# A change to a kernel

A Trainium2 kernel in raw Bass. Each change is traced through the code before it is run; then its result is given, and at the end why.

## The inputs

The reference program's inputs, by name, type and shape:

~~~text
x: float32 [2, 1024, 256]
ctx_1024: float32 [2, 77, 256]
fside_1x16xSxS2_0: float32 [1, 16, 1024, 77]
mask_Bx1x1xS2_ff0: float32 [2, 1, 1, 77]
L0_attn_Wq: float32 [256, 256]
L0_attn_Wk: float32 [256, 256]
L0_attn_Wv: float32 [256, 256]
L0_attn_Wff: float32 [256, 256]
L0_attn_bff: float32 [256]
L0_xattn_Wq: float32 [256, 1024]
L0_xattn_Wk: float32 [256, 1024]
L0_xattn_Wv: float32 [256, 1024]
L0_xattn_Wo: float32 [1024, 256]
L0_xattn_bo: float32 [256]
L0_ffn_ln_g: float32 [256]
L0_ffn_ln_b: float32 [256]
L0_ffn_attn_w: float32 [256, 256]
L0_ffn_attn_b: float32 [256]
L0_ffn_gate_w: float32 [256, 8]
L0_ffn_w1: float32 [8, 256, 1024]
L0_ffn_b1: float32 [8, 1024]
L0_ffn_w2: float32 [8, 1024, 256]
L0_ffn_b2: float32 [8, 256]
L0_ffn_next_w: float32 [256, 256]
L0_ffn_next_b: float32 [256]
L1_attn_adj_rows: int32 [32768]
L1_attn_adj_cols: int32 [32768]
L1_attn_adj_vals: float32 [32768]
L1_attn_wq: float32 [256, 64]
L1_attn_wk: float32 [256, 64]
L1_attn_wv_w: float32 [256, 256]
L1_attn_wv_b: float32 [256]
L1_attn_qkv_w: float32 [256, 1536]
L1_attn_out_w: float32 [512, 256]
L1_attn_out_b: float32 [256]
L1_attn_conv_w: float32 [8, 1, 33, 1]
L1_xattn_Wq: float32 [256, 1024]
L1_xattn_Wk: float32 [256, 1024]
L1_xattn_Wv: float32 [256, 1024]
L1_xattn_Wo: float32 [1024, 256]
L1_ffn_Wg: float32 [8, 256, 256]
L1_ffn_Wu: float32 [8, 256, 256]
L1_ffn_Wd: float32 [8, 256, 256]
L1_ffn_Wr: float32 [256, 8]
L1_ffn_temperature: float32 [1]
~~~

## The kernel

This version passes the check below. Parts that the changes do not touch are left out, as marked.

~~~python
import math
from contextlib import ExitStack
import numpy as np
import concourse.bass as bass
from concourse import mybir
F32 = mybir.dt.float32
F32R = mybir.dt.float32r
BF16 = mybir.dt.bfloat16
I32 = mybir.dt.int32
ALU = mybir.AluOpType
ACT = mybir.ActivationFunctionType
AX = mybir.AxisListType.X
# ... lines 13 to 27 left out
    def wait_ge(self, signal, n):
        self.wait_value(signal, signal.base + n * signal.step)
# ... lines 30 to 33 left out
    def step(self, ins, signal=None):
# ... lines 35 to 45 left out
        orders = [self.lasting() for _ in range(5)]
        self.pe, self.dve, self.act, self.pool, self.sp = [
            Engine(e, o) for e, o in zip((nc.tensor, nc.vector, nc.scalar, nc.gpsimd, nc.sync), orders)]
        self.orders = orders
# ... lines 50 to 86 left out
def mm(pe, o, l, r, first=True, last=True):
    return pe.e.matmul(o, l, r, start=first, stop=last, skip_group_check=True)
# ... lines 89 to 100 left out
def dma(q, o, i):
    return q.e.dma_start(raw(o), raw(i))
# ... lines 103 to 107 left out
class Edges:
# ... lines 109 to 169 left out
        ins = ts(v, self.PL[:, 2:3], self.PL[:, 0:1], 64.0, None, ALU.is_lt, None)
# ... lines 171 to 175 left out
        ins = ts(v, self.PL[:, 2:3], self.PL[:, 2:3], 2.0 ** 100, None, ALU.mult, None)
# ... lines 177 to 194 left out
        ins = ts(v, self.GP[:, 1:2], self.PL[:, 0:1], -log4, 95 * log4, ALU.mult, ALU.add)
# ... lines 196 to 242 left out
    def lot_dve(self, v, i):
        lot = slice(64 * i, 64 * i + 64)
# ... lines 245 to 290 left out
        ins = v.e.bn_stats(SA[:, i, 0:6], K.X[:, i, :])
    v.step(ins)
    for i in range(16):
        ins = v.e.bn_aggr(SA[:, i, 6:8], SA[:, i, 0:6])
# ... lines 295 to 302 left out
def stage_a(K, block):
    A, X, XT, ident, bank = K.A, K.X, K.XT, K.ident, K.bank
    pe, v, s, g, sp = K.pe, K.dve, K.act, K.pool, K.sp
# ... lines 306 to 315 left out
    HL = K.HL
# ... lines 317 to 321 left out
    WV = sb(c, "a_WV", [128, 2, 256])
# ... lines 323 to 334 left out
    m_in = [K.landing() for _ in range(2)]
# ... lines 336 to 344 left out
    ROOTS = (slice(0, 8), *(slice(t, t + 1) for t in range(8, 16)))
# ... lines 346 to 355 left out
        for kt in range(3):
# ... lines 357 to 359 left out
        for kt in range(3, 8):
# ... lines 361 to 376 left out
        for kt in range(8):
# ... lines 378 to 463 left out
    def tensor(_):
        free = {}
        def bank_free(bk):
            if bk in free:
                pe.wait_ge(*free[bk])
        for job in jobs:
            kind, *a = job
            bk = place.get(job)
            if kind == "xt":
                i, = a
                pe.wait_ge(ident_pool, 1)
                bank_free(bk)
# ... lines 476 to 478 left out
            elif kind == "prep":
                b, gi, half, which = a
                W = WP[which]
                src = slice(b * 1024 + half * 512, b * 1024 + half * 512 + 512)
                pe.wait_ge(wp_dve, which + 1)
                bank_free(bk)
# ... lines 485 to 488 left out
            elif kind == "prep_v":
                b, kt = a
                src = slice(b * 1024 + kt * 128, b * 1024 + kt * 128 + 128)
                pe.wait_ge(wv_in, 1)
                bank_free(bk)
# ... lines 494 to 497 left out
            elif kind == "ctx":
                b, = a
                pe.wait_ge(cx_in, 1)
                bank_free(bk)
# ... lines 502 to 505 left out
            elif kind == "edges":
                bank_free(bk)
                E.setup_pe(pe, ident[:, :], bank(bk))
                free[bk] = (E.vp_dve, 1)
            elif kind == "sums":
                bank_free(bk)
                E.sum_two_pe(pe, a[0], bank(bk))
                free[bk] = (E.part_act, a[0] + 1)
            elif kind == "s":
# ... lines 515 to 520 left out
                bank_free(bk)
                for e in range(2):
                    rows = slice(64 * e, 64 * e + 48)
                    ins = mm(pe, bank(bk + e), QS[k % 3][rows, cc, qh * 512 + qt * 128:qh * 512 + qt * 128 + 128],
                             KS[k % 3][rows, cc, 512 * kh:512 * kh + 512])
                ins.then_inc(*smax_pe.up())
                free[bk] = (smax_dve, nth[job])
            elif kind == "m":
                u, = a
                pe.wait_ge(mrow_dve, u + 1)
                bank_free(bk)
                pe.e.transpose(bank(bk)[0:16, 0:128], MM[:, :], ident[:, :]).then_inc(*mrow_pe.up())
                free[bk] = (mt_act, u + 1)
            elif kind == "st":
# ... lines 535 to 538 left out
                pe.wait_ge(m_in[u % 2], 2 * (u // 2 + 1))
                bank_free(bk)
                rows = slice(64 * e, 64 * e + 64)
                mm(pe, bank(bk), KS[k % 3][rows, cc, kt * 128:kt * 128 + 128],
                   QS[k % 3][rows, cc, qh * 512:qh * 512 + 512]).then_inc(*st_pe.up())
                free[bk] = (st_act, nth[job])
            elif kind == "pv":
# ... lines 546 to 549 left out
                if kt == 0:
                    bank_free(7)
# ... lines 552 to 557 left out
            elif job == ("scale", 15):
                pe.wait_ge(ou_act, 16)
                bank_free(bk)
# ... lines 561 to 563 left out
            elif kind == "out":
# ... lines 565 to 571 left out
                bank_free(bk)
# ... lines 573 to 576 left out
            elif kind == "turn":
                i, = a
                bank_free(bk)
# ... lines 580 to 582 left out
    def vector(_):
# ... lines 584 to 593 left out
        for job in jobs:
            kind, *a = job
            bk = place.get(job)
            if kind == "prep":
                b, gi, half, which = a
                H, L = HL[2 * which], HL[2 * which + 1]
                cols = slice(half * 512, half * 512 + 512)
# ... lines 601 to 603 left out
                tt(v, L[:, cols], bank(bk), H[:, cols].bitcast(F32), ALU.subtract).then_inc(*prep_dve.up())
# ... lines 605 to 630 left out
            elif kind == "scale" and a[0] == 15:
# ... lines 632 to 634 left out
                for h in range(2):
                    cols = slice(256 * h, 256 * h + 256)
                    ins = v.e.reciprocal(RB[1][:, cols], bank(bk)[:, cols])
                    v.step(ins, rb_dve)
                    tt(v, OT[:, 3, 512 + 256 * h:768 + 256 * h], OU[1][:, cols], RB[1][:, cols], ALU.mult).then_inc(
# ... lines 640 to 658 left out
    def stack(q, k, part):
# ... lines 660 to 664 left out
        S, parts = ((QS, (0, 1, 0)), (KS, (2, 2, 3)))[part % 2]
        e, r = divmod(part // 2, 3)
        rows = slice(64 * (k % 2) + 32 * e, 64 * (k % 2) + 32 * e + 32)
        dma(q, S[i][64 * e + 16 * r:64 * e + 16 * r + 16, :, :], HL[parts[r]][rows, :]).then_inc(*stack_in[i].up())
    def scalar(_):
        s.wait_ge(eps_pool, 1)
        for job in jobs:
# ... lines 672 to 681 left out
            elif kind == "prep":
                b, gi, half, which = a
                cols = slice(half * 512, half * 512 + 512)
# ... lines 685 to 687 left out
                s.e.copy(HL[2 * which][:, cols], bank(bk)).then_inc(*prep_act.up())
# ... lines 689 to 776 left out
    def sync(_):
# ... lines 778 to 791 left out
        for job in jobs:
# ... lines 793 to 816 left out
            elif kind == "m":
# ... lines 818 to 822 left out
                for e in range(2):
                    dma(sp, QS[(4 * b + g4) % 3][64 * e + 48:64 * e + 49, :, qh * 512:qh * 512 + 512],
                        mdram[u % 2][8 * e:8 * e + 8, :].rearrange("(o c t) q -> o c (t q)", o=1, c=2)).then_inc(
                        *m_in[u % 2].up())
# ... lines 827 to 860 left out
def stage_ctx(K, block, pre, scale, W, gate=None):
    A, X, XT, CT, bank = K.A, K.X, K.XT, K.CT, K.bank
    pe, v, s, g, sp = K.pe, K.dve, K.act, K.pool, K.sp
# ... lines 864 to 905 left out
    groups = [slice(0, 6), slice(6, 12), slice(12, 16)]
    thirds = [range(0, 3), range(3, 6), range(6, 8)]
    rows = [128] * 9 + [80]
# ... lines 909 to 998 left out
    def tensor(_):
        K.behind(pe)
        free = {}
        def bank_free(bk):
            for signal, n in free.get(bk, ()):
                pe.wait_ge(signal, n)
        for job in jobs:
            kind, *a = job
            bk = place.get(job)
            if kind in ("k", "vt"):
# ... lines 1009 to 1012 left out
                bank_free(bk)
# ... lines 1014 to 1019 left out
            elif kind == "wt":
                q, = a
                pe.wait_ge(W.wq_in, 2)
                bank_free(bk)
# ... lines 1024 to 1030 left out
            elif kind == "m":
# ... lines 1032 to 1035 left out
                for e in range(2):
                    bank_free(bk + e)
# ... lines 1038 to 1044 left out
            elif kind == "u":
# ... lines 1046 to 1048 left out
                for e in range(2):
                    bank_free(bk + e)
# ... lines 1051 to 1057 left out
            elif kind == "scores":
# ... lines 1059 to 1063 left out
                for bk, gr in enumerate(groups):
                    bank_free(bk)
# ... lines 1066 to 1071 left out
            elif kind in ("front", "lturn"):
                t, = a
                bank_free(7)
                gate.tensor(t, 7)
                free[7] = [(gate.xt_act, t + 1)]
            elif kind == "turn":
# ... lines 1078 to 1080 left out
                for q in range(3):
                    bk = 3 + q
                    bank_free(bk)
                    for j in range(4 if q < 2 else 2):
                        n = rows[4 * q + j]
# ... lines 1086 to 1089 left out
            elif kind == "out":
# ... lines 1091 to 1093 left out
                bank_free(6)
                for j in range(10):
                    ins = mm(pe, bank(6)[:, 0:256], PT[0:rows[j], i % 2, j, :], UO[i // 8][0:rows[j], j, :], j == 0, j == 9)
                ins.then_inc(*wo_pe.up())
                free[6] = [(y_dve, i + 1)]
            elif kind == "xt":
                i, = a
                bank_free(7)
# ... lines 1102 to 1119 left out
    def vector(_):
        K.behind(v)
        for job in jobs:
# ... lines 1123 to 1201 left out
            elif kind == "xt" and first:
                i, = a
                cols = slice(128 * i, 128 * i + 128)
                v.wait_ge(xt_act, i + 1)
                v.wait_ge(u_pe, 8)
                tt(v, K.fine[i // 8][:, :, 128 * (i % 8):128 * (i % 8) + 128], halves(bank(7)[:, 0:256]),
                   K.coarse[:, :, cols].bitcast(F32), ALU.subtract).then_inc(*xl_dve.up())
            elif kind == "norm":
                q, = a
                four = slice(4 * (q % 2), 4 * (q % 2) + 4)
# ... lines 1212 to 1216 left out
    def scalar(_):
        K.behind(s)
        for job in jobs:
# ... lines 1220 to 1283 left out
            elif kind == "root":
                q, = a
                four = slice(4 * (q % 2), 4 * (q % 2) + 4)
# ... lines 1287 to 1343 left out
def stage_c(K, block):
    A, X, XT, ident, bank = K.A, K.X, K.XT, K.ident, K.bank
    pe, v, s, g, sp = K.pe, K.dve, K.act, K.pool, K.sp
# ... lines 1347 to 1350 left out
    QH = [sb(c, f"c_QH{i}", [128, 512], F32R) for i in range(3)]
    QL = [sb(c, f"c_QL{i}", [128, 512], F32R) for i in range(3)]
    KH = [sb(c, f"c_KH{i}", [128, 1024], F32R) for i in range(2)]
    KL = [sb(c, f"c_KL{i}", [128, 1024], F32R) for i in range(2)]
    MR = [sb(c, f"c_MR{i}", [128, 512], F32R) for i in range(3)]
    ON = sb(c, "c_ON", [128, 128], F32R)
# ... lines 1357 to 1376 left out
    m_in = [K.landing() for _ in range(2)]
# ... lines 1378 to 1503 left out
            if t < 16:
                yield "out", t
                yield "send", 1
            if t < 17:
                yield "root", t - 8
                yield "norm", t - 1
            if t > 9:
                yield "turn", t - 2
    ROOTS = (slice(0, 8), *(slice(t, t + 1) for t in range(8, 16)))
    def turn_bank(t):
        return 7 if t < 8 else 6 + t % 2
    jobs = list(schedule())
    nth = numbered(jobs)
    def chained(w):
        return w + 1 - directs(w)
    def directs(w):
        return sum(map(direct, range(w + 1)))
    def added(t):
        w, n = divmod(t, 8)
        return (acc_dve, leads(w) + max(n, 1)) if n <= lead(w) else (acc_pool, 7 * w - leads(w) + n - lead(w))
    def tensor(_):
        K.behind(pe)
        free = {}
        def bank_free(bk):
            if bk in free:
                pe.wait_ge(*free[bk])
        def product(w, P, bk, src):
            b = P // 8
            pe.wait_ge(ws_dve, 2 * P + 2 - w)
            if b:
                pe.wait_ge(fine_in, 2 if P > 8 else 1)
            fine = WVF if P > 8 else WOF
            high, low = WS[w]
            parts = [(W, part, k) for k in range(2) for W, part in (
                (high, XH[k][:, src]), (low, XH[k][:, src]), (high, fine[:, k, src.start - 1024 * b:src.stop - 1024 * b]))]
            for q, (W, part, k) in enumerate(parts):
                ins = mm(pe, bank(bk), W[:, k, :], part, q == 0, q == 5)
            return ins
        for job in jobs:
            kind, *a = job
            if kind == "prep_k":
                P, half = a
                b, p = divmod(P, 8)
                bk = prep_bank(P, True)
                src = slice(b * 1024 + half * 512, b * 1024 + half * 512 + 512)
                bank_free(bk)
                product(1, P, bk, src).then_inc(*k_pe.up())
                free[bk] = (kl_dve, nth[job])
            elif kind == "prep_q":
                w, = a
                b, u = divmod(w, 16)
                p, qh = divmod(u, 2)
                bk = prep_bank(w // 2, False)
                src = slice(b * 1024 + qh * 512, b * 1024 + qh * 512 + 512)
                bank_free(bk)
                product(0, w // 2, bk, src).then_inc(*q_pe.up())
                free[bk] = (ql_dve, w + 1)
            elif kind == "s":
                w, j = a
                P = w // 2
                kh, qt = divmod(j, 4)
                pe.wait_ge(qh_act, w + 1)
                pe.wait_ge(kh_act, 2 * P + kh + 1)
                bank_free(0)
                for h in range(2):
                    rows = slice(64 * h, 64 * h + 64)
                    ins = mm(pe, bank(h), QH[w % 3][rows, qt * 128:qt * 128 + 128],
                             KH[P % 2][rows, 512 * kh:512 * kh + 512])
                ins.then_inc(*smax_pe.up())
                free[0] = (smax_dve, nth[job])
            elif kind == "m":
                w, = a
                pe.wait_ge(mrow_dve, w + 1)
                bank_free(7)
                pe.e.transpose(bank(7)[0:8, 0:128], MM[:, :], ident[:, :]).then_inc(*mrow_pe.up())
                free[7] = (mt_dve, w + 1)
            elif kind == "st":
                w, kt = a
                P, t = w // 2, 8 * w + kt
                bk = 2 + 2 * (t % 2)
# ... lines 1584 to 1598 stand in the diff
                w, kt = a
                b, u = divmod(w, 16)
                p, t = u // 2, 8 * w + kt
                pe.wait_ge(st_act, t + 2)
                pe.wait_ge(v_act, 8 * (b + 1))
                pe.wait_ge(v_dve, 8 * (b + 1))
                if kt == 0:
                    bank_free(6)
                for i in range(2):
                    for h in range(2):
                        ins = mm(pe, bank(6)[64 * h:64 * h + 64, :], VV[:, kt + i, 128 * p + 64 * h:128 * p + 64 * h + 64],
                                 PB[(t + i) % NP][:, h, :], kt + i == 0, kt + i == 7)
                ins.then_inc(*pv_pe.up())
                free[6] = (ou_act, w + 1)
            elif kind == "sum":
                w, = a
                pe.wait_ge(acc_dve, leads(w + 1))
                if lead(w) < 7:
                    pe.wait_ge(acc_pool, 7 * (w + 1) - leads(w + 1))
                bank_free(7)
                for h in range(2):
                    ins = mm(pe, bank(7)[64 * h:64 * h + 64, :], K.onesf[:, 0:64], AC[w % 2][:, h, :])
                ins.then_inc(*sum_pe.up())
                free[7] = (rb_dve, directs(w)) if direct(w) else (sr_act, chained(w))
            elif kind == "turn_x":
                b, kt = a
                bk = x_bank(b, kt)
                bank_free(bk)
                transposed(K, pe, X, 8 * b + kt, bk, xv_pe)
                free[bk] = (xv_act, nth[job])
            elif kind == "prep_v":
                b, kt = a
                xk = halves(K.LS[:, kt % 4, :])
                pe.wait_ge(xv_act, nth[job])
                for h in range(2):
                    bk = 2 + 2 * (kt % 2) + h
                    bank_free(bk)
                    mm(pe, bank(bk), xk[:, 0, :], W0.WV[:, 0, 512 * h:512 * h + 512], True, False)
                    mm(pe, bank(bk), xk[:, 1, :], W0.WV[:, 1, 512 * h:512 * h + 512], False, True).then_inc(*v_pe.up())
                    free[bk] = (v_dve if h else v_act, nth[job])
            elif kind == "out":
                t, = a
                bk = 2 + t % 4
                pe.wait_ge(ot_pool, 16 * (t // 8) + 15 + t % 8 // 4)
                pe.wait_ge(wo_in, 1)
                bank_free(bk)
                for p in range(8):
                    ins = mm(pe, bank(bk)[:, 0:256], OT[:, p, t % 8 * 128:t % 8 * 128 + 128], W0.WO[:, p, :], p == 0, p == 7)
                ins.then_inc(*wo_pe.up())
                free[bk] = (wo_dve, t + 1)
            elif kind == "turn":
                t, = a
                bk = turn_bank(t)
                bank_free(bk)
                pe.wait_ge(norm_done, t + 1)
                transposed(K, pe, X, t, bk, xt_pe)
                free[bk] = (xt_act, t + 1)
    def x_bank(b, kt):
        return (0 if b else 6) + kt % 2
    def prep_bank(P, key):
        return 7 if P or key else 6
    def weight(w, P, k):
        return (W0.WQ, W0.WK)[w][k][:, P % 8 * 128:P % 8 * 128 + 128]
    def vector(_):
        K.behind(v)
        for job in jobs:
            kind, *a = job
            if kind == "fine":
                P, w = a
                v.wait_ge(ws_act, 2 * P + 2 - w)
                for k in range(2):
                    ins = tt(v, WS[w][1][:, k, :], weight(w, P, k), WS[w][0][:, k, :].bitcast(F32), ALU.subtract)
                ins.then_inc(*ws_dve.up())
            elif kind == "prep_k":
                P, half = a
                cols = slice(half * 512, half * 512 + 512)
                v.wait_ge(kh_act, nth[job])
                tt(v, KL[P % 2][:, cols], bank(prep_bank(P, True)), KH[P % 2][:, cols].bitcast(F32), ALU.subtract).then_inc(*kl_dve.up())
            elif kind == "prep_q":
                w, = a
                v.wait_ge(qh_act, w + 1)
                tt(v, QL[w % 3][:, :], bank(prep_bank(w // 2, False)), QH[w % 3][:, :].bitcast(F32), ALU.subtract).then_inc(*ql_dve.up())
# ... lines 1681 to 1745 left out
    def scalar(_):
        K.behind(s)
        for job in jobs:
            kind, *a = job
            if kind == "coarse":
                P, w = a
                if P and w:
                    s.wait_ge(k_pe, 2 * P)
                elif P:
                    s.wait_ge(q_pe, 2 * P)
                if P % 8 == 1:
                    s.wait_ge(v_pe, 16 * (P // 8 + 1))
                for k in range(2):
                    ins = s.e.copy(WS[w][0][:, k, :], weight(w, P, k))
                ins.then_inc(*ws_act.up())
            elif kind == "prep_k":
                P, half = a
                cols = slice(half * 512, half * 512 + 512)
                s.wait_ge(k_pe, nth[job])
                if P > 1:
                    s.wait_ge(st_pe, 16 * (P - 1))
                s.e.copy(KH[P % 2][:, cols], bank(prep_bank(P, True))).then_inc(*kh_act.up())
            elif kind == "prep_q":
# ... lines 1769 to 1772 left out
                s.e.copy(QH[w % 3][:, :], bank(prep_bank(w // 2, False))).then_inc(*qh_act.up())
# ... lines 1774 to 1776 left out
                s.wait_ge(st_pe, t + 1)
                if t >= NP:
                    s.wait_ge(pv_pe, (t - NP) // 2 + 1)
                    s.wait_ge(*added(t - NP))
                s.e.activation(PB[t % NP][:, :, :].rearrange("p h n -> p (h n)"), bank(2 + 2 * (t % 2), 2), ACT.Exp,
                               scale=0.125).then_inc(*st_act.up())
            elif kind == "turn_ou":
                w, = a
                b, u = divmod(w, 16)
                p, qh = divmod(u, 2)
                s.wait_ge(pv_pe, 4 * (w + 1))
                if b:
                    s.wait_ge(wo_pe, 8)
                else:
                    s.wait_ge(K.fine_out, 1)
                s.e.copy(OT[:, p, qh * 512:qh * 512 + 512], bank(6)).then_inc(*ou_act.up())
            elif kind == "sum" and not direct(a[0]):
                w, = a
                s.wait_ge(sum_pe, w + 1)
                if chained(w) > 1:
                    s.wait_ge(s_out, 2 * (chained(w) - 1))
                s.e.copy(SR[:, :], bank(7)).then_inc(*sr_act.up())
            elif kind == "turn_x":
                b, kt = a
                s.wait_ge(xv_pe, nth[job])
                if kt < 4:
                    s.wait_ge(q_pe, 16 * b + 2)
                if nth[job] > 4:
                    s.wait_ge(v_pe, 2 * (nth[job] - 4))
                s.e.copy(halves(K.LS[:, kt % 4, :]), halves(bank(x_bank(b, kt))[:, 0:256])).then_inc(*xv_act.up())
            elif kind == "prep_v":
                b, kt = a
                s.wait_ge(v_pe, 2 * nth[job] - 1)
                if b:
                    s.wait_ge(pv_pe, 64)
                s.e.copy(VV[:, kt, 0:512], bank(2 + 2 * (kt % 2))).then_inc(*v_act.up())
            elif kind == "root":
                r, = a
                s.wait_ge(var_dve, r + 1)
                s.e.activation(K.SA[:, ROOTS[r], 9], K.SA[:, ROOTS[r], 7], ACT.Sqrt,
                               bias=K.epsc[:, 0:1]).then_inc(*sd_act.up())
            elif kind == "turn":
                t, = a
                s.wait_ge(xt_pe, t + 1)
                s.e.copy(XT[:, :, t * 128:t * 128 + 128], halves(bank(turn_bank(t))[:, 0:256])).then_inc(*xt_act.up())
    def gpsimd(_):
        K.behind(g)
        g.step(g.e.memset(ON[:, :].bitcast(F32), 1.0))
        for i in range(3):
            g.step(g.e.memset(MR[i][:, :].bitcast(F32), 0.0), fill_pool)
        for job in jobs:
            kind, *a = job
            if kind == "send":
                E.send(g, a[0])
            elif kind == "acc":
                w, kt = a
                t = 8 * w + kt
                g.wait_ge(st_act, t + 1)
                g.wait_ge(acc_dve, leads(w + 1))
                g.step(tt(g, AC[w % 2][:, :, :], AC[w % 2][:, :, :], PB[t % NP][:, :, :], ALU.add), acc_pool)
            elif kind == "scale":
                w, = a
                b, u = divmod(w, 16)
                p, qh = divmod(u, 2)
                ot = OT[:, p, qh * 512:qh * 512 + 512]
                if direct(w):
                    g.wait_ge(rb_dve, directs(w))
                else:
                    g.wait_ge(r_in, 2 * chained(w))
                g.wait_ge(ou_act, w + 1)
                g.step(tt(g, ot, ot, RB[w % 2][:, :], ALU.mult), ot_pool)
    def sync(_):
        K.behind(sp)
        for job in jobs:
            kind, *a = job
            if kind == "m":
                w, = a
                sp.wait_ge(mt_dve, w + 1)
                dma(sp, mdram[w % 2], MT[:, w % 2, :]).then_inc(*m_out[w % 2].up())
                sp.wait_ge(m_out[w % 2], w // 2 + 1)
# ... lines 1857 to 1864 stand in the diff
                n, = a
                if n == 3:
                    sp.wait_ge(q_pe, 32)
                    K.consts.load(sp, A)
                elif n == 1:
                    sp.wait_ge(q_pe, 18)
                    dma(sp, W0.WO, A["L0_xattn_Wo"].rearrange("(c p) n -> p c n", p=128)).then_inc(*wo_in.up())
                else:
                    sp.wait_ge(K.fine_out, 1)
                    if n:
                        sp.wait_ge(v_pe, 32)
                    else:
                        sp.wait_ge(q_pe, 16)
                    dma(sp, WVF if n else WOF, K.fdram).then_inc(*fine_in.up())
            elif kind == "spread":
                w, = a
                sp.wait_ge(sr_act, chained(w))
                for h in range(2):
                    dma(sp, sdram[h:h + 1, :], SR[64 * h:64 * h + 1, :]).then_inc(*s_out.up())
                sp.wait_ge(s_out, 2 * chained(w))
                if chained(w) > 1:
                    sp.wait_ge(rq_dve, chained(w) - 1)
                dma(sp, SQ[:, :], sdram.rearrange("h (p k) -> (h p) k", k=8)).then_inc(*s_in.up())
            elif kind == "recip":
                w, = a
                sp.wait_ge(rq_dve, chained(w))
                dma(sp, rdram, RQ[:, :]).then_inc(*r_out.up())
                sp.wait_ge(r_out, chained(w))
                if w > 1:
                    sp.wait_ge(ot_pool, w - 1)
                for h in range(2):
                    dma(sp, RB[w % 2][64 * h:64 * h + 64, :],
                        rdram[64 * h:64 * h + 64, :].rearrange("p k -> (p k)").rearrange("(o n) -> o n", o=1).broadcast_to(
                            [64, 512])).then_inc(*r_in.up())
    K.run(block, tensor, vector, scalar, gpsimd, sync)
    c.close()
def row(K, name, n=256):
    return K.A[name].rearrange("(o d) -> o d", o=1).broadcast_to([128, n])
class Consts:
    def __init__(self, K):
        self.CR = K.over("f_CR", "LS", 0, [84, 128], F32)
        self.AW = K.over("f_AW", "LS", 512, [128, 2, 256], F32)
        self.cr_in, self.aw_in = K.lasting(16), K.lasting(16)
    def load(self, sp, A):
        for place, name in ((slice(0, 64), "L0_ffn_b1"), (slice(64, 80), "L0_ffn_b2")):
            dma(sp, self.CR[place, :], A[name].rearrange("e (f p) -> (e f) p", p=128)).then_inc(*self.cr_in.up())
        for place, name in ((slice(80, 82), "L0_ffn_ln_g"), (slice(82, 84), "L0_ffn_ln_b")):
            dma(sp, self.CR[place, :], A[name].rearrange("(f p) -> f p", p=128)).then_inc(*self.cr_in.up())
        dma(sp, self.AW[:, :, :], A["L0_ffn_attn_w"].rearrange("(c p) n -> p c n", p=128)).then_inc(*self.aw_in.up())
def stage_f(K, block):
    A, X, XT, bank = K.A, K.X, K.XT, K.bank
    pe, v, s, g, sp = K.pe, K.dve, K.act, K.pool, K.sp
    c = ExitStack()
    sb = K.sb
    GT = sb(c, "f_GT", [128, 2, 2048])
    NW = sb(c, "f_NW", [128, 2, 256])
    AB = sb(c, "f_AB", [128, 256])
    NBB = sb(c, "f_NB", [128, 256])
    W1 = [sb(c, f"f_W1{i}", [128, 2, 1024]) for i in range(2)]
    W2 = [sb(c, f"f_W2{i}", [128, 8, 256]) for i in range(2)]
    HT = [sb(c, f"f_HT{i}", [128, 8, 256]) for i in range(2)]
    YT = [sb(c, f"f_YT{i}", [128, 2, 256]) for i in range(2)]
    TN = sb(c, "f_TN", [128, 4, 256])
    TM = sb(c, "f_TM", [128, 4, 256])
    CC = sb(c, "f_CC", [128, 84])
    CR, AW = K.consts.CR, K.consts.AW
    cr_in, aw_in = K.consts.cr_in, K.consts.aw_in
    rows_in, nw_in, ahead_in = [K.landing() for _ in range(3)]
    w1_in = [K.landing() for _ in range(2)]
    w2_in = [K.landing() for _ in range(2)]
    cc_pe, cc_dve, sd_act, n_dve, nt_pe, nt_act = K.signals(6)
    a_pe, a_dve, at_dve, gt_pe, gt_act = K.signals(5)
    h_pe, h_act, y_pe, y_dve, o_pe, o_dve, gelu_act, sum_dve = K.signals(8)
    var_dve, root_act, x_dve, xt_pe, xt_act, xl_dve = K.signals(6)
    gt_pair = [GT[:, k, :].rearrange("p (m t) -> p m t", m=2) for k in range(2)]
    SA = K.SA
    by_half = SA[:, :, :].rearrange("p (m e) n -> p m e n", m=2)
    tiles = [e + 8 * m for e in range(8) for m in range(2)]
    LATE = (slice(0, 6), slice(6, 8))
    def schedule():
# ... lines 1945 to 2204 left out
def stage_d(K, block, W1, tiles):
    A, X, XT, bank = K.A, K.X, K.XT, K.bank
    pe, v, s, g, sp = K.pe, K.dve, K.act, K.pool, K.sp
# ... lines 2208 to 2234 left out
    WQ, WK, WV, WO = tiles
# ... lines 2236 to 2344 left out
    def tensor(_):
        K.behind(pe)
        free = {}
        def bank_free(bk):
            for signal, n in free.get(bk, ()):
                pe.wait_ge(signal, n)
        def product(o, left, right, done):
            for p in range(4):
                for h in range(2):
                    rows = slice(64 * h, 64 * h + 64)
                    ins = mm(pe, o[rows, p, :], left[rows, p, :], right[rows, p, :])
            ins.then_inc(*done.up())
        for job in jobs:
            kind, *a = job
            bk = place.get(job)
            if bk is not None:
                bank_free(bk)
# ... lines 2362 to 2377 left out
            elif kind == "a2":
                pe.wait_ge(l_act, 2)
                for bp in range(8):
                    b, p = divmod(bp, 4)
                    for h in range(2):
                        rows = slice(64 * h, 64 * h + 64)
                        ins = mm(pe, bank(2)[rows, 64 * bp:64 * bp + 64], LL[0][rows, p, 64 * b:64 * b + 64],
                                 LL[1][rows, p, 64 * b:64 * b + 64])
# ... lines 2386 to 2464 left out
            elif kind == "s3":
                p, = a
                bank_free(bk + 1)
# ... lines 2468 to 2510 left out
            elif kind == "o":
# ... lines 2512 to 2515 left out
                for h in range(2):
                    rows = slice(64 * h, 64 * h + 64)
                    ins = mm(pe, o[rows, :], M["W2"][rows, p, :], A1T[rows, p, 512 * half:512 * half + 512], True, False)
# ... lines 2519 to 2567 left out
    def vector(_):
# ... lines 2569 to 2571 left out
        for h in range(2):
            rows = slice(64 * h, 64 * h + 64)
            v.e.tensor_copy(M["I4"][rows, :, :],
                            K.ident[rows, 64 * h:64 * h + 64].unsqueeze(1).broadcast_to([64, 4, 64])).then_inc(*i4_dve.up())
        for job in jobs:
# ... lines 2577 to 2582 left out
            elif kind == "l":
# ... lines 2584 to 2586 left out
                for h in range(2):
                    rows = slice(64 * h, 64 * h + 64)
                    ins = v.e.tensor_copy(LB[w][rows, :, 64 * h:64 * h + 64], LL[w][rows, :, 0:64])
# ... lines 2590 to 2784 left out
    def gpsimd(_):
# ... lines 2786 to 2789 left out
        for h in range(2):
            rows = slice(64 * h, 64 * h + 64)
            g.step(g.e.memset(BO[rows, 64 * h:64 * h + 64], 1.0), bo_pool)
# ... lines 2793 to 2815 left out
class Gate:
# ... lines 2817 to 2846 left out
    ROOTS = (slice(0, 4), slice(4, 16))
# ... lines 2848 to 2892 left out
class Experts:
    def __init__(self, K, tiles):
        WQ, WK, WV, WO = [t[:, :, :].rearrange("p a n -> p (a n)") for t in tiles]
# ... lines 2896 to 2915 left out
def stage_h(K, block, out):
    A, X, XT, SA, bank = K.A, K.X, K.XT, K.SA, K.bank
    pe, v, s, g, sp = K.pe, K.dve, K.act, K.pool, K.sp
# ... lines 2919 to 2926 left out
    HL = [sb(c, f"h_HL{i}", [128, 2, 512], F32R) for i in range(2)]
# ... lines 2928 to 3171 left out
def build(nc, A, out):
    with ExitStack() as ctx:
        K = Kernel(nc, ctx, A)
        PS = ctx.enter_context(nc.psum_tensor("PS", [128, 4096], F32))
        K.bank = lambda i, n=1: PS[:, 512 * i:512 * (i + n)]
# ... lines 3177 to 3189 left out
        K.HL = [K.sb(parts, f"a_{n}", [128, 1024], F32R) for n in ("QH", "QL", "KH", "KL")]
        QH, QL, KH, KL = [t[:, :].bitcast(F32) for t in K.HL]
        K.W0 = Weights(K, (QH, QL), (KH, KL))
        ectx = ExitStack()
        K.edges = Edges(K, ectx)
        with nc.Block() as block:
# ... lines 3196 to 3209 left out
            WQ, WK, WV = [K.sb(last, "g_" + n, [128, 2, 1024]) for n in ("WQ", "WK", "WV")]
            WO = K.sb(last, "g_WO", [128, 8, 256])
# ... lines 3212 to 3216 left out
            left, gate = stage_d(K, block, W1, (WQ, WK, WV, WO))
            stage_ctx(K, block, "g_", 1.0, W1, gate)
            left.close()
# ... lines 3220 to 3254 left out
~~~

## The check

Each version is built for the chip and then run in the instruction-level simulator with its race detector on. The run must end, and the outputs must be finite and agree with the reference within bounds. A version can fail by a data race, a semaphore race, a deadlock, NaN or inf, wrong values, a read of memory that it has not written, or a refusal by the build. The simulator fills memory that was never written with NaN and refuses most reads of bytes that still belong to an earlier tile. The race detector takes semaphore waits and drains, with what follows from them, as order. Queue order serves between TensorE's matmuls and transposes, except in the row-tile case below; on another engine it does not order a compute instruction's write after an earlier compute instruction's read, whatever the distance. It also counts as data races, when nothing orders them, two engines on one PSUM bank and 32-partition quadrant, reads included; two matmuls from different row tiles of one tiling mode into one bank and quadrant; and two Pool instructions in which different Q7 cores both read or both write the same 16 partitions, the cores being counted from each operand's start partition. A wait on an engine's compute instruction covers its earlier compute instructions. Most reads of SBUF or PSUM bytes last written under another tensor's name are refused, padding included.

## Change 1, to the kernel above

~~~diff
--- before.py
+++ after.py
@@ -1584,15 +1584,19 @@
                 cols = slice(kt * 128, kt * 128 + 128)
                 pe.wait_ge(ql_dve, w + 1)
                 pe.wait_ge(kl_dve, 2 * P + kt // 4 + 1)
-                bank_free(bk)
-                bank_free(bk + 1)
+                if kt % 2 == 0:
+                    pe.wait_ge(m_in[w % 2], 4 * (w // 2 + 1))
+                    for step_bank in (2, 4):
+                        bank_free(step_bank)
+                    for h in range(2):
+                        for i in range(2):
+                            rows = slice(64 * h + 32 * i, 64 * h + 32 * i + 32)
+                            mm(pe, bank(2 + 2 * i + h), ON[rows, :], MR[w % 3][rows, :], True, False)
                 for i, (left, right) in enumerate(((KH[P % 2][:, cols], QH[w % 3]), (KH[P % 2][:, cols], QL[w % 3]),
-                                                   (KL[P % 2][:, cols], QH[w % 3]), (ON[:, :], MR[w % 3]))):
-                    if i == 3:
-                        pe.wait_ge(m_in[w % 2], 2 * (w // 2 + 1))
+                                                   (KL[P % 2][:, cols], QH[w % 3]))):
                     for h in range(2):
                         rows = slice(64 * h, 64 * h + 64)
-                        ins = mm(pe, bank(bk + h), left[rows, :], right[rows, :], i == 0, i == 3)
+                        ins = mm(pe, bank(bk + h), left[rows, :], right[rows, :], False, i == 2)
                 ins.then_inc(*st_pe.up())
                 free[bk] = free[bk + 1] = (st_act, t + 1)
             elif kind == "pv":
@@ -1857,8 +1861,9 @@
                 sp.wait_ge(fill_pool, 3)
                 if w > 2:
                     sp.wait_ge(st_pe, 8 * (w - 2))
-                for h in range(2):
-                    dma(sp, MR[w % 3][64 * h:64 * h + 1, :],
+                for r in range(4):
+                    h = r // 2
+                    dma(sp, MR[w % 3][32 * r:32 * r + 1, :],
                         mdram[w % 2][4 * h:4 * h + 4, :].rearrange("j q -> (j q)").rearrange("(o n) -> o n", o=1)).then_inc(
                         *m_in[w % 2].up())
             elif kind == "fetch":
~~~

### Trace

1. Hunks in order.
 - Hunk 1a (`st`, PE): `bank_free(bk)` and `bank_free(bk + 1)` go. On even kt there come one wait on `m_in[w % 2]` for 4 per round, `bank_free` of 2 and 4, and four 32-row matmuls of `ON` by `MR[w % 3]` into banks 2 to 5.
 - Hunk 1b: the product list loses its `ON`/`MR` entry, the three products use first=False, and last falls on i == 2.
 - Hunk 2 (`sync`, `m`): four DMAs instead of two fill `MR` rows 0, 32, 64 and 96, each counting on `m_in[w % 2]`.

2. Does each preload use the right row and bank? The rows are 64h+32i, and the bank is 2+2i+h.
 - (h,i) = (0,0): rows 0-31, bank 2. (0,1): rows 32-63, bank 4. (1,0): rows 64-95, bank 3. (1,1): rows 96-127, bank 5.
 - The DMA writes row 32r with h = r // 2, and r = 2h+i, so each slice holds its head's maximum row once.
 - `bk = 2 + 2 * (t % 2)` with t = 8w+kt gives bank 2 for even kt and bank 4 for odd kt, so i matches the step's parity. The values are right.

3. Are the other 31 rows of each slice written? `g.e.memset(MR[i][:, :].bitcast(F32), 0.0)` fills all 128 partitions, and sp waits `fill_pool` for 3. The `ON` memset is earlier on Pool, so that wait covers it. PE reaches both through `m_in`. This closes.

4. Does accumulation start properly? The preload has first=True with 128 output partitions and 512 columns. The Trainium skill's PSUM page says that this clears the whole bank's bits over the written quadrants and then sets them for the output, so the products with first=False add. `skip_group_check=True` is in `mm`. This holds if nothing else writes bank 4 or 5 between the even and the odd step.

5. Do row tiles collide?
 - Bank 4 takes rows 32-63 in 32-row mode, then rows 0-63 in 64-row mode. Bank 5 takes 96-127, then 64-127.
 - Within one mode each bank sees one row tile only: 32-row tiles at 0, 64, 32, 96 for banks 2, 3, 4, 5, and 64-row tiles at 0 or 64. The check's rule concerns different row tiles of one tiling mode, and here the two modes overlap in rows.
 - Start partitions 0, 32, 64 and 96 are legal tile positions. No fault here.

6. `m_in` counts. For w = 0, four DMAs make 4, and the wait is 4*(0+1) = 4. For w = 2 it is 8, on the same signal. For w = 31 (parity 1) it is 4*16 = 64, after sixteen rounds. The first wait of round w still stands in st(w,0), so later `m` jobs keep their order behind it. `sp.wait_ge(st_pe, 8 * (w - 2))` covers all `st` jobs of w-3, whose preloads precede their `st_pe` increment. `MR` reuse is ordered.

7. Does the earlier wait for bank 4 make a cycle? At even t, `free[4]` is `(st_act, t)`, the exponent of step t-1. That exponent needs `pv_pe` for (t-1-NP)//2+1, an earlier pair. The value of NP and the interleaving are left out, so no cycle can be shown.

8. Which waits went with the removed block? Before, each step called `bank_free(bk)` and `bank_free(bk + 1)`, so banks 2, 3, 4 and 5 were all awaited. Now only 2 and 4 are. Is `free[3]` always equal to `free[2]`, and `free[5]` to `free[4]`?
 - After an `st` they are: `free[bk] = free[bk + 1] = (st_act, t + 1)`.
 - After `prep_v` they are not: `free[bk] = (v_dve if h else v_act, nth[job])`. Banks 2 and 4 carry ScalarE's signal, banks 3 and 5 VectorE's.
 - After `out` they are not: `bk = 2 + t % 4` and `free[bk] = (wo_dve, t + 1)`, a separate entry per bank.

9. Trace `prep_v` by hand. kt = 6 writes banks 2 and 3, and kt = 7 writes banks 4 and 5. `bank_free` for kt = 6 and 7 waited for VectorE's copies of kt = 4 and 5 only. At the next even `st` of batch 0, `bank_free(2)` and `bank_free(4)` wait on `v_act`. VectorE's reads of bank 3 (kt = 6) and bank 5 (kt = 7) are named by neither. The preload with first=True writes both banks.

10. Can another wait in `st` cover them? `ql_dve` and `kl_dve` belong to `prep_q` and `prep_k`. For batch 1, `turn_x` waits `s.wait_ge(q_pe, 16 * b + 2)`, that is 18, so the products of w = 16 and 17 come before the V work, and `ql_dve` for 17 comes from before the V copies. `kl_dve` for 17 likewise belongs to an early `prep_k`. `m_in` covers VectorE only as far as `mt_dve` of w = 16. The `pv` job has `pe.wait_ge(v_dve, 8 * (b + 1))`, but only after st steps t and t+1. The order of `m` against `prep_v` is left out.

11. Trace batch 0's `out` jobs. `turn_ou` of batch 1 has `s.wait_ge(wo_pe, 8)`, so out 0 to 7 precede the end of w = 16, and `ot_pool` needs up to 16 scales, so they come after w = 15's work. They fall at or among the `st` jobs of w = 16 or the next ones. Out 7 sits in bank 5 with `wo_dve` 8. `bank_free(4)` reaches out 6 (`wo_dve` 7), and `bank_free(2)` reaches out 4 (`wo_dve` 5). By then `m_in` and `ql_dve` of that w are older. Nothing printed in `st` orders the evacuation of bank 5 before the preload.

12. A second effect of the same placement: an `out` job between an even and an odd step in bank 4 or 5 would clear the preload, giving wrong values. The position is left out, so this stays possible only.

13. Weighing. Values, row tiles, counts and `MR` writes hold. The dropped wait on bank 5 leaves VectorE's PSUM read after out 7 unordered against PE's preload, and a PSUM bank conflict counts as a race. Only unseen schedule lines could cover it. The forecast is a data race, with wrong values from a wiped preload behind it.

Verdict before the run: it fails with a data race (chance of passing: 27 in 100).

### Result

The version failed with a data race.

~~~text
PsumBankConflict: PSUM bank conflict (core 0): DVE READ(PS) and the earlier PE WRITE(PS) both use PSUM bank 5, partitions 0-31, and nothing orders them: the earlier instruction is PE instruction #4570 and engine DVE is only synchronized with PE instructions through #4554.
Prior Instruction I-11156 :  PE Matmult out=[dt.float32@PS_set+2560:[[4096, 128], [1, 512]]] in=[dt.float32r@c_QH1_set+32768:[[512, 64], [1, 512]], dt.float32r@c_KL0_set+65664:[[1024, 64], [1, 128]]] start_tensor_calc=False stop_tensor_calc=True tile_size=(64, 128) tile_position=(64, 0)  update:S[s34]++1
Current Instruction I-14166 : DVE TensorTensor wait:S[s50]>=9 out=[dt.float32@X_set+1792:[[4096, 128], [1, 256]]] in=[dt.float32@PS_set+2560:[[4096, 128], [1, 256]], dt.float32@X_set+1792:[[4096, 128], [1, 256]]] op=AluOpType.add  update:S[s51]++1
~~~

## Trying a fix

Step 11 found this. `X_set+1792` is tile 7, so DVE's read is out 7's; `c_QH1` and `c_KL0`, column 128, make PE #4570 st(16,1). Its bank 5 needs `wo_dve` 8, held by `free[5]` only. The even step's preload must await all four banks it writes.

~~~diff
--- before.py
+++ after.py
@@ -1587,5 +1587,5 @@
                 if kt % 2 == 0:
                     pe.wait_ge(m_in[w % 2], 4 * (w // 2 + 1))
-                    for step_bank in (2, 4):
+                    for step_bank in range(2, 6):
                         bank_free(step_bank)
                     for h in range(2):
~~~

Each even step now awaits the recorded readers of banks 2 to 5 before any preload, out 7's and VectorE's `prep_v` copies included. After an `st` the added waits repeat those of banks 2 and 4, so a new deadlock is unlikely. The odd step still has no bank wait: a left-out job using bank 4 or 5 between the steps would wipe the preload. The earlier run raised no such conflict up to w = 16. Chance of passing: 83 in 100.

The patched version passed the check.

The run confirms that awaiting banks 3 and 5 closes the race, with values agreeing in the simulator; the patched version was not run on a chip. It cures the fault and keeps the change, giving up any overlap of step (16, 0) with out 7's evacuation. "make PE #4570 st(16,1)" is too strong: those operands also fit w = 1, 4, 13, 25 and 28; out 7's need of `ot_pool` 16 and `turn_ou`'s `wo_pe` 8 point to 16.

## Why change 1 failed

The deciding rule is the check's: two engines on one PSUM bank and quadrant need an order, reads included. Before the change each step's `bank_free(bk + 1)` gave it for banks 3 and 5.

A chip would be harmed too: PE may overwrite out 7's sum before VectorE reads it, and the Trainium skill's PSUM page says that such an overlap raises an error and that the read mostly returns wrong data.

The trace in hindsight. The forecast of a data race was right. Step 8 decided it, by finding that the paired banks' entries part after `out` and `prep_v`, and step 11 named the very entry.

Step 11's reason for "so they come after w = 15's work" is too weak: `15 + t % 8 // 4` gives 15 for out 0 to 3, so those need only the scales through w = 14; out 4 to 7 need 16. Its placing of the jobs among the `st` jobs rested on left-out schedule lines. Four preloads and two steps of six products make 16 matmuls, the distance between the message's two PE numbers, so out 7 likely stands just before step (16, 0).

The message does not report the `prep_v` race of steps 9 and 10, and there is none: in batch 0 `m_in` covers VectorE's copies through `mt_dve` of w = 0, and in batch 1 out 1 and out 3 await them by `v_dve`. Step 12's wiped preload is not guarded by the patch, but the patched version's values agree in the simulator. Step 7's cycle did not appear in its run, which also awaits bank 4 on even steps. Step 7 is too general in "At even t, `free[4]` is `(st_act, t)`": that holds only where an `st` was the last job in bank 4, and after out 6 the entry is `(wo_dve, 7)`.

To carry over. When a per-bank wait is hoisted over several PSUM banks, check that the waits kept still order the release of each bank skipped, after every kind of job that uses it and not only after the job being changed. A shared signal is not enough: out 6 and out 7 both release by `wo_dve`, and the count awaited, 7, does not cover 8.
